# A change to a kernel

A Trainium2 kernel in raw Bass. Each change is traced through the code before it is run; then its result is given, and at the end why.

## The kernel

This version passes the check below. Parts that the changes do not touch are left out, as marked.

~~~python
from contextlib import ExitStack
import concourse.bass as bass
from concourse import mybir
P = 128
ALU = mybir.AluOpType
ACT = mybir.ActivationFunctionType
F32 = mybir.dt.float32
BF16 = mybir.dt.bfloat16
F16 = mybir.dt.float16
I32 = mybir.dt.int32
AX = mybir.AxisListType.X
RMAX = bass.bass_isa.ReduceOp.max
RADD = bass.bass_isa.ReduceOp.add
LN_EPS = 1e-5
EPS = 1e-10
CLIP = 1.0 - 1e-7
NEG_BIG = -9000000000000000.0
GB = 4
SLOTS = 16
BPW = 3
TILES = 5
def gnn_program(nc, x, adj, weight, bias, node_w, edge_w, W1, out):
    N, D = x.shape
    NB = N // P
    NG = NB // GB
    assert NG % 2 == 0 and NG >= 4
    KD = D // P
    DY = D + 1
    DYP = DY + 3
    CH = 512
    NCH = N // CH
    WORK = 30240
    P0_AT = 23500
    KEY = 256
    BITS = N // KEY
    UNITS = 2
    UW = N // UNITS
    GT = GB * TILES
    EW = TILES * P
    EXP = 127 + 8
    MASK = -(1 << 23)
    TPC = CH // P
    table_h = nc.dram_tensor("table_h", [N, D], F32, kind="Internal").ap()
    table_y = nc.dram_tensor("table_y", [N, DYP], F32, kind="Internal").ap()
    rows = lambda t: t.rearrange("(b p) d -> p b d", p=P)
    x_r, out_r, th_r, ty_r = rows(x), rows(out), rows(table_h), rows(table_y)
    with ExitStack() as ctx:
        def sb(name, shape, dt=F32):
            return ctx.enter_context(nc.sbuf_tensor(name, shape, dt))
        def sem(name):
            return ctx.enter_context(nc.semaphore(name))
        bank = [ctx.enter_context(nc.psum_tensor(f"bank{i}", [P, CH], F32)) for i in range(8)]
# ... lines 53 to 55 left out
        w1 = sb("w1", [P, KD, D])
        bias_bc = sb("bias_bc", [P, D])
        eps_t = sb("eps_t", [P, 1])
        GXW = 3 * D // 2
        gx = sb("gx", [P, NB, GXW])
        gx_b = gx[:, :, :].rearrange("p b c -> p (b c)").bitcast(BF16).rearrange("p (b c) -> p b c", b=NB)
        x1 = gx[:, :, 0:D]
# ... lines 63 to 65 left out
        col = sb("col", [P, 24, NB])
        cs = lambda k: col[:, k, :]
        front = sb("front", [P, 3, 2 * GB * D])
        xs = front[:, 0, :].rearrange("p (k b d) -> p k b d", k=2, b=GB)
        hs = front[:, 1, :].rearrange("p (k b d) -> p k b d", k=2, b=GB)
        hT = front[:, 2, :].rearrange("p (k b c n) -> p k b c n", k=2, b=GB, c=KD)
        S1g = sb("S1g", [P, 2, GB])
# ... lines 73 to 75 left out
        rstd = sb("rstd", [P, GB])
        nmr = sb("nmr", [P, GB])
        fs = sb("fs", [P, 4, D])
        work = sb("work", [P, WORK])
        def arena(off, *shape, dt=F32):
            n = 1
            for s in shape:
                n *= s
            words = n if dt == F32 else (n + 1) // 2
            v = work[:, off:off + words]
            if dt != F32:
                v = v.bitcast(dt)
            if len(shape) == 2:
                v = v.rearrange("p (a b) -> p a b", a=shape[0])
            if len(shape) == 3:
                v = v.rearrange("p (a b c) -> p a b c", a=shape[0], b=shape[1])
            return v, off + words
        bar = sem("bar")
        bars = {}
        def barrier(eng):
            n = bars.get(eng, 0) + 1
            bars[eng] = n
            eng.drain().then_inc(bar, 1)
            eng.wait_ge(bar, 5 * n)
        def staged(eng, body):
            def step(n):
                stage = lambda d: (n - d, (n - d) % 2) if 0 <= n - d < NG else None
                body(stage(0), stage(1), stage(2), stage(3))
            for n in range(3):
                step(n)
            with eng.Fori(0, (NG - 3) // 2) as j:
                for k in (0, 1):
                    g = 2 * j + k
                    body((g + 3, 1 - k), (g + 2, k), (g + 1, 1 - k), (g, k))
            for n in range(3 + (NG - 3) // 2 * 2, NG + 3):
                step(n)
        grp = lambda g: bass.ds(g * GB, GB) if not isinstance(g, int) else slice(g * GB, g * GB + GB)
        at = lambda b, n=1: bass.ds(b, n) if not isinstance(b, int) else slice(b, b + n)
        class Front:
            def __init__(self, t):
                self.x_in = [sem(f"{t}_x_in0"), sem(f"{t}_x_in1")]
                self.x_used = sem(f"{t}_x_used")
                self.var = sem(f"{t}_var")
                self.sqrt = sem(f"{t}_sqrt")
                self.rstd = sem(f"{t}_rstd")
                self.h = sem(f"{t}_h")
                self.t = sem(f"{t}_t")
                self.hT = sem(f"{t}_hT")
                self.prod = sem(f"{t}_prod")
                self.prod_used = sem(f"{t}_prod_used")
        f0 = Front("f0")
        f1 = Front("f1")
        def front_stats(d, f, src, g):
            for b in range(GB):
                d.bn_stats(stats[:, b, :], src[:, b, :])
            d.drain()
            for b in range(GB):
                d.bn_aggr(mv[:, b, :], stats[:, b, :])
            d.drain().then_inc(f.var, 1)
        def front_scale(d, f, g):
            d.wait_ge(f.sqrt, g + 1)
            d.reciprocal(rstd[:, :], std[:, :])
            d.drain()
            d.scalar_tensor_tensor(nmr[:, :], mv[:, :, 0], -1.0, rstd[:, :], ALU.mult, ALU.mult)
            d.drain().then_inc(f.rstd, 1)
        def front_std(a, f, g):
            a.wait_ge(f.var, g + 1)
            a.activation(std[:, :], mv[:, :, 1], ACT.Sqrt, bias=eps_t[:, 0:1])
            a.drain().then_inc(f.sqrt, 1)
        def front_norm(a, f, src, g, k):
            a.wait_ge(f.rstd, g + 1)
            a.wait_ge(f.t, GB * (g + 1))
            for b in range(GB):
                a.activation(hs[:, k, b, :], src[:, b, :], ACT.Relu, bias=nmr[:, b:b + 1],
                             scale=rstd[:, b:b + 1]).then_inc(f.h, 1)
        def front_transpose(t, f, g, k):
            t.wait_ge(f.hT, g + 1)
            for b in range(GB):
                t.wait_ge(f.h, GB * g + b + 1)
                for c in range(KD):
                    last = t.transpose(bank[b // 2][:, ((b % 2) * KD + c) * P:((b % 2) * KD + c + 1) * P],
                                       hs[:, k, b, c * P:(c + 1) * P], ident[:, :])
                last.then_inc(f.t, 1)
        def front_hT(d, f, g, k):
            d.wait_ge(f.prod, GB * (g + 1))
            for j in range(GB // 2):
                d.wait_ge(f.t, GB * (g + 2) + 2 * j + 2)
                d.tensor_copy(hT[:, k, 2 * j:2 * j + 2, :, :].rearrange("p b c n -> p (b c n)"), bank[j][:, :])
            d.drain().then_inc(f.hT, 1)
        def front_product(t, f, rhs, n, g, k):
            t.wait_ge(f.hT, g + 2)
            t.wait_ge(f.prod_used, g + 1)
            for b in range(GB):
                for c in range(KD):
                    last = t.matmul(bank[2 + b][:, 0:n], hT[:, k, b, c, :], rhs[:, c, 0:n],
                                    start=(c == 0), stop=(c == KD - 1))
                last.then_inc(f.prod, 1)
        ew, o = arena(P0_AT, KD, D)
        ewT, o = arena(o, KD, D)
# ... lines 175 to 188 left out
        s_red = sem("s_red")
        s_all = sem("s_all")
        s_negmax = sem("s_negmax")
        s_exp = sem("s_exp")
        hn, o = arena(0, NB, D)
        hnT, o = arena(o, KD, N)
        em, o = arena(o, N)
# ... lines 196 to 204 left out
        A = {n: sem("ga_" + n) for n in (
            "hn", "staged", "stage_free", "setT", "setTc", "adj", "x", "done", "gT", "gTc", "scores",
            "masked", "max", "exp", "weights", "pt", "ptc", "agg", "aggc", "aggT", "aggTc", "proj")}
        def ga_sp(e):
            e.dma_start(hn, th_r).then_inc(A["hn"], 16)
            with e.Fori(0, NB) as i:
                e.wait_ge(A["done"], i + 1)
                e.dma_start(ad, adj[bass.ds(i * P, P), :]).then_inc(A["adj"], 16)
                e.dma_start(xr, x[bass.ds(i * P, P), :]).then_inc(A["x"], 16)
            e.wait_ge(A["done"], NB + 1)
        def ga_dve(d):
            d.sem_inc(A["done"], 1)
            d.sem_inc(A["masked"], 2)
            d.wait_ge(A["hn"], 16)
            with d.Fori(0, NB) as t:
                d.wait_ge(A["stage_free"], t + 1)
                d.tensor_copy(stg, hn[:, bass.ds(t, 1), :])
                d.drain().then_inc(A["staged"], 1)
            with d.Fori(0, NB) as i:
                d.wait_ge(A["adj"], 16 * (i + 1))
# ... lines 225 to 375 left out
        L = {n: sem("fa_" + n) for n in (
# ... lines 377 to 424 left out
        def fast_load(e):
            with e.Fori(0, (NB - 2) // 2) as j:
                for n in range(2):
                    for h in range(UNITS):
                        e.wait_ge(L["conv"], 2 * UNITS * j + UNITS * n + h + 1)
                        e.dma_start(adu[:, n, h, :], adj[bass.ds((2 * j + 2 + n) * P, P), h * UW:(h + 1) * UW]) \
                            .then_inc(L["adj"][n][h], 16)
# ... lines 432 to 491 left out
        def fast_pool(p):
            def body(wd, ls, at_, ag_):
                if ls:
                    g, k = ls
                    p.wait_ge(L["agg"], GB * g + 2)
                    p.wait_ge(L["idx"], g + 1)
                    p.sem_inc(s_go, 1)
                    for n in range(GT):
                        if n == GT // 2:
                            p.wait_ge(L["agg"], GB * g + GB)
                            p.sem_inc(s_go, 1)
                        p.indirect_dma_start(gat[:, k, n, :], None, table_h,
                                             bass.IndirectOffsetOnAxis(ix[:, k, n:n + 1], 0)) \
                            .then_inc(L["gat"][k][n // TILES], 16)
                    p.wait_ge(L["x1"], GB * g + GB)
                    p.dma_start(xr2[:, k, :, :], x_r[:, grp(g), :]).then_inc(L["x"], 16)
                    p.wait_ge(L["x"], 16 * (g + 1))
                    for b in range(GB):
                        p.tensor_tensor(xr2[:, k, b, :], xr2[:, k, b, :], bias_bc[:, :], ALU.add)
                    p.drain().then_inc(L["xb"], 1)
            staged(p, body)
        ix = ixf.bitcast(I32)
        def fast_flag(p):
            p.wait_ge(L["flag1"], 1)
            p.partition_all_reduce(badc[:, 1:2], badc[:, 0:1], P, RMAX)
            p.drain()
            p.tensor_copy(flag[:, :], badc[:, 1:2])
            p.drain()
        def general_if(eng, general=None, fast=None):
            f = eng.value_load(flag[0:1, 0:1], min_val=0, max_val=1)
            with eng.If(f > 0):
                if general:
                    general(eng)
                eng.nop()
            with eng.Else():
                if fast:
                    fast(eng)
                eng.nop()
        BY_DVE = GT - 10
        EB = (3, 4, 5)
        def fast_pe(t):
            t.sem_inc(L["pack"], UNITS)
            t.sem_inc(L["agg"], 2 * GB)
            t.sem_inc(L["proj"], 2)
            def body(wd, ls, at_, ag_):
                def pack(u):
                    if wd:
# ... lines 539 to 548 left out
                        last.then_inc(L["pack"], 1)
                def proj(b):
                    if not ag_:
                        return
                    g, k = ag_
                    t.wait_ge(L["aggc"], GB * g + b + 1)
                    if b == 0:
                        t.wait_ge(L["x1"], GB * g + 2 * GB)
                    if b == 2 and at_:
                        t.wait_ge(L["otc"], GB * at_[0] + GB + 1)
                    for c in range(KD):
                        last = t.matmul(bank[7 - b // 2][:, b % 2 * D:(b % 2 + 1) * D], aT[:, b % 2, c, :], w0[:, c, :],
                                        start=(c == 0), stop=(c == KD - 1))
                    last.then_inc(L["proj"], 1)
                def ott(b):
                    if at_:
# ... lines 565 to 676 left out
            d.sem_inc(L["x1"], 2 * GB)
# ... lines 678 to 875 left out
        mx, o = arena(0, NB, D)
        ys, o = arena(o, NB, DYP)
        ys = ys.rearrange("p (g b) d -> p g b d", g=NG)
        sq, o = arena(o, GB, D)
        assert o <= WORK, o
        s_sq = sem("s_sq")
        s_sq1 = sem("s_sq1")
        s_gm = sem("s_gm")
        s_ysz = sem("s_ysz")
        s_ys = [sem("s_ys_act"), sem("s_ys_dve")]
        s_tyo = sem("s_tyo")
        s_asked = sem("s_asked")
        s_answered = sem("s_answered")
        asked, answered = [0], [0]
        def ask(d):
            asked[0] += 1
            d.drain().then_inc(s_asked, 1)
            d.wait_ge(s_answered, asked[0])
        def answer(a, o_, i_, func, then_func=None):
            answered[0] += 1
            a.wait_ge(s_asked, answered[0])
            a.activation(o_, i_, func)
            a.drain().then_inc(s_answered, 1)
            if then_func is not None:
                a.activation(tab[:, :], eps_t[:, :], then_func)
        def then(d, ins):
            d.drain()
        def root(d, i_):
            d.tensor_scalar(i_, i_, EPS * EPS, None, ALU.max)
            ask(d)
# ... lines 906 to 919 left out
        S1, S2, XN, MN, ATH, Z, TH, R, Q, GAM, GR, GM1, T1, T2, T3 = (cs(k) for k in range(15))
        def mobius_dve(d):
            root(d, S1)
            root(d, S2)
            artanh(d, ATH, XN, T1, T2, T3)
            then(d, d.reciprocal(T1, XN))
            then(d, d.tensor_tensor(T1, T1, MN, ALU.mult))
            d.tensor_tensor(Z, T1, ATH, ALU.mult)
            ask(d)
            then(d, d.reciprocal(T1, MN))
            d.tensor_tensor(R, TH, T1, ALU.mult)
            then(d, d.tensor_scalar(T2, MN, EPS, None, ALU.is_gt))
            then(d, d.tensor_tensor(R, R, T2, ALU.mult))
            then(d, d.tensor_tensor(Q, R, R, ALU.mult))
            then(d, d.tensor_tensor(Q, Q, S2, ALU.mult))
            then(d, d.tensor_scalar(Q, Q, -1.0, 1.0, ALU.mult, ALU.add))
            then(d, d.reciprocal(T1, Q))
            then(d, d.tensor_scalar(GAM, T1, 2.0, 1e-15, ALU.mult, ALU.max))
            d.tensor_tensor(GR, GAM, R, ALU.mult)
            then(d, d.tensor_scalar(GM1, GAM, 1.0, None, ALU.subtract))
        def mobius_act(a):
            answer(a, XN, S1, ACT.Sqrt)
            answer(a, MN, S2, ACT.Sqrt, ACT.Ln)
            answer(a, ATH, T2, ACT.Ln, ACT.Tanh)
            answer(a, TH, Z, ACT.Tanh)
        nom, nom_end = arena(0, NB, DY)
# ... lines 946 to 949 left out
        M = {n: sem("gm_" + n) for n in ("y", "adj", "adj_used", "t", "tc", "nom", "nomc", "alpha")}
        def gm_sp(e):
            e.dma_start(yr, ty_r).then_inc(M["y"], 16)
            with e.Fori(0, NB) as i:
                e.wait_ge(M["t"], NCH * (i + 1))
                e.wait_ge(M["alpha"], i + 1)
                e.dma_start(ad2, adj[bass.ds(i * P, P), :]).then_inc(M["adj"], 16)
# ... lines 957 to 996 left out
        def squares(d, n):
            v = nom[:, at(n), 0:D]
            d.scalar_tensor_tensor(fs[:, 0, :], v, 0.0, v, ALU.max, ALU.mult, accum_out=SP[:, at(n)])
            d.scalar_tensor_tensor(fs[:, 1, :], v, 0.0, v, ALU.min, ALU.mult, accum_out=SN[:, at(n)])
# ... lines 1001 to 1013 left out
        F = {n: sem("fm_" + n) for n in (
# ... lines 1015 to 1022 left out
        def fm_pool(p):
            p.iota(iow2, pattern=[[1, EW]], base=0, channel_multiplier=0, allow_small_or_imprecise_dtypes=True)
            p.tensor_copy(idb2, ident[:, :])
            p.drain().then_inc(F["const"], 1)
            with p.Fori(0, NG // 2) as j:
                for k in (0, 1):
                    g = 2 * j + k
                    p.wait_ge(F["idx"], g + 1)
                    p.wait_ge(F["nom"], GB * g + GB)
                    p.sem_inc(s_go, 1)
                    for n in range(GT):
                        p.indirect_dma_start(gt2[:, k, n, :], None, table_y,
                                             bass.IndirectOffsetOnAxis(ix2[:, k, n:n + 1], 0)) \
                            .then_inc(F["gat"][k][n // TILES], 16)
        def fm_dve(d):
            d.sem_inc(F["m"], 2)
            d.wait_ge(F["const"], 1)
            def group(g, k, squared):
                d.wait_ge(F["nom"], GB * g + GB)
                d.tensor_copy(ix2[:, k, :], idx[:, bass.ds(g * GT, GT) if not isinstance(g, int)
                                                else slice(g * GT, (g + 1) * GT)])
                d.tensor_copy(se2[:, k, 0:GB], first_e[:, grp(g)])
                d.tensor_copy(se2[:, k, GB:2 * GB], last_e[:, grp(g)])
                d.drain().then_inc(F["idx"], 1)
                for b in range(GB):
                    d.wait_ge(F["t"], GB * g + b + 1)
                    then(d, d.tensor_scalar(mm1, iow2, se2[:, k, GB + b:GB + b + 1], None, ALU.is_lt))
                    d.scalar_tensor_tensor(mm2[:, b % 2, :], iow2, se2[:, k, b:b + 1], mm1, ALU.is_ge, ALU.mult)
                    d.drain().then_inc(F["m"], 1)
                    if squared:
                        d.wait_ge(F["nomc"], GB * g - GB + b + 3)
                        squares(d, g * GB - GB + b)
            group(0, 0, False)
            group(1, 1, True)
            with d.Fori(0, NG // 2 - 1) as j:
                for k in (0, 1):
                    group(2 * j + 2 + k, k, True)
            for b in range(GB):
                n = NB - GB + b
                d.drain()
                d.wait_ge(F["nomc"], n + 3)
                squares(d, n)
        def fm_pe(t):
            t.sem_inc(F["t"], 2)
            t.sem_inc(F["nom"], 2 * GB)
            t.wait_ge(F["const"], 1)
            with t.Fori(0, NG // 2) as j:
                for k in (0, 1):
                    g = 2 * j + k
                    for b in range(GB):
                        t.wait_ge(F["m"], GB * g + b + 3)
                        t.wait_ge(F["tc"], GB * g + b + 1)
                        tb = bank[6 + b % 2][:, :].bitcast(BF16)
                        for q in range(TILES):
                            last = t.transpose(tb[:, q * P:(q + 1) * P], mm2[:, b % 2, q * P:(q + 1) * P], idb2)
                        last.then_inc(F["t"], 1)
                        t.wait_ge(F["tc"], GB * g + b + 3)
                        t.wait_ge(F["gat"][k][b], 8 * TILES * (g - k) + 16 * TILES)
                        t.wait_ge(F["nomc"], GB * g + b + 1)
                        for q in range(TILES):
                            last = t.matmul(bank[4 + b % 2][:, 0:DY], otf[:, b % 2, q, :],
                                            gt2[:, k, b * TILES + q, 0:DY], start=(q == 0), stop=(q == TILES - 1))
                        last.then_inc(F["nom"], 1)
        def fm_act(a):
            a.sem_inc(F["tc"], 2)
            a.sem_inc(F["nomc"], 2)
            with a.Fori(0, NG // 2) as j:
                for k in (0, 1):
                    g = 2 * j + k
                    for b in range(GB):
                        a.wait_ge(F["t"], GB * g + b + 3)
                        a.wait_ge(F["nom"], GB * g + 2 * GB + b - 1)
                        a.activation(otf[:, b % 2, :, :],
                                     bank[6 + b % 2][:, :].bitcast(BF16)[:, 0:EW].rearrange("p (q n) -> p q n", q=TILES),
                                     ACT.Copy).then_inc(F["tc"], 1)
                        a.wait_ge(F["nom"], GB * g + 2 * GB + b + 1)
                        a.activation(nom[:, at(g * GB + b), :], bank[4 + b % 2][:, 0:DY], ACT.Copy)
                        a.drain().then_inc(F["nomc"], 1)
        S0, DN, RD, S4, WW, NN, TA, SS1, FF, S5, F3, U1, U2, U3, U4, SP, SN = (cs(k) for k in range(17))
        den = nom[:, :, D]
        def midpoint_dve(d):
            d.tensor_tensor(S0, SP, SN, ALU.add)
            then(d, d.tensor_scalar(U1, den, 0.0, None, ALU.is_ge))
            then(d, d.tensor_scalar(U1, U1, 2.0, -1.0, ALU.mult, ALU.add))
            then(d, d.tensor_tensor(DN, den, U1, ALU.mult))
            then(d, d.scalar_tensor_tensor(DN, DN, EPS, U1, ALU.max, ALU.mult))
            then(d, d.reciprocal(RD, DN))
            then(d, d.tensor_tensor(S4, S0, RD, ALU.mult))
            then(d, d.tensor_tensor(S4, S4, RD, ALU.mult))
            then(d, d.tensor_scalar(U1, S4, -1.0, 1.0, ALU.mult, ALU.add))
            d.tensor_scalar(U1, U1, EPS, None, ALU.max)
            ask(d)
            then(d, d.tensor_scalar(U2, U2, 1.0, None, ALU.add))
            then(d, d.reciprocal(WW, U2))
            then(d, d.tensor_tensor(U4, WW, WW, ALU.mult))
            then(d, d.tensor_tensor(U4, U4, S4, ALU.mult))
            then(d, d.tensor_copy(U1, U4))
            root(d, U1)
            artanh(d, TA, NN, U1, U2, U3)
            d.tensor_tensor(TA, TA, alpha[:, :], ALU.mult)
            ask(d)
            then(d, d.reciprocal(U1, NN))
            then(d, d.tensor_tensor(SS1, TA, U1, ALU.mult))
            then(d, d.tensor_tensor(U4, U4, SS1, ALU.mult))
            then(d, d.tensor_tensor(U4, U4, SS1, ALU.mult))
            root(d, U4)
            artanh(d, TA, NN, U1, U2, U3)
            then(d, d.reciprocal(U1, NN))
            then(d, d.tensor_tensor(FF, TA, U1, ALU.mult))
            then(d, d.tensor_tensor(FF, FF, SS1, ALU.mult))
            then(d, d.tensor_tensor(FF, FF, WW, ALU.mult))
            then(d, d.tensor_tensor(FF, FF, RD, ALU.mult))
            then(d, d.tensor_scalar(U1, FF, 0.0, None, ALU.is_ge))
            d.tensor_scalar(U2, U1, -1.0, 1.0, ALU.mult, ALU.add)
            then(d, d.tensor_tensor(S5, SP, U1, ALU.mult))
            then(d, d.tensor_tensor(U2, SN, U2, ALU.mult))
            then(d, d.tensor_tensor(S5, S5, U2, ALU.add))
            then(d, d.tensor_tensor(S5, S5, FF, ALU.mult))
            then(d, d.tensor_tensor(S5, S5, FF, ALU.mult))
            root(d, S5)
            ask(d)
            then(d, d.reciprocal(U1, NN))
            then(d, d.tensor_tensor(F3, TA, U1, ALU.mult))
            then(d, d.tensor_tensor(F3, F3, FF, ALU.mult))
        def midpoint_act(a):
            a.activation(tab[:, :], eps_t[:, :], ACT.Sqrt)
            a.drain()
            answer(a, U2, U1, ACT.Sqrt)
            answer(a, NN, U1, ACT.Sqrt, ACT.Ln)
            answer(a, TA, U2, ACT.Ln, ACT.Tanh)
            answer(a, TA, TA, ACT.Tanh, ACT.Sqrt)
            answer(a, NN, U4, ACT.Sqrt, ACT.Ln)
            answer(a, TA, U2, ACT.Ln, ACT.Sqrt)
            answer(a, NN, S5, ACT.Sqrt, ACT.Tanh)
            answer(a, TA, NN, ACT.Tanh)
        s_u = sem("s_u")
        s_us = sem("s_us")
        s_o = sem("s_o")
        s_out = sem("s_out")
        block = ctx.enter_context(nc.Block())
        @block.sync
        def _(e):
            def load(g, k):
                e.wait_ge(f0.x_used, g + 1)
                e.dma_start(xs[:, k, :, :], x_r[:, grp(g), :]).then_inc(f0.x_in[k], 16)
            load(0, 0)
            e.dma_start(ew, edge_w.rearrange("(c p) d -> p c d", p=P)).then_inc(s_w, 16)
            e.dma_start(nw, node_w.rearrange("(c p) d -> p (c d)", p=P), allow_slow_non_contiguous=True).then_inc(s_w, 16)
            load(1, 1)
            e.dma_start(w0[:, :, :], weight.rearrange("(c p) d -> p c d", p=P)).then_inc(s_w2, 16)
            e.dma_start(w1[:, :, :], W1.rearrange("(c p) d -> p c d", p=P)).then_inc(s_w2, 16)
            e.dma_start(bias_bc[:, :], bias.rearrange("(a d) -> a d", a=1).broadcast_to([P, D])).then_inc(s_w2, 16)
            for n in range(2):
                for h in range(UNITS):
                    e.dma_start(adu[:, n, h, :], adj[n * P:(n + 1) * P, h * UW:(h + 1) * UW]).then_inc(L["adj"][n][h], 16)
            def store(g, k):
                e.wait_ge(f0.h, GB * (g + 1))
                e.dma_start(th_r[:, grp(g), :], hs[:, k, :, :]).then_inc(s_th[k], 16)
            with e.Fori(0, (NG - 2) // 2) as j:
                for k in (0, 1):
                    store(2 * j + k, k)
                    load(2 * j + k + 2, k)
            store(NG - 2, 0)
            store(NG - 1, 1)
            fast_load(e)
            barrier(e)
            general_if(e, ga_sp)
            barrier(e)
            for g in range(NG):
                e.wait_ge(s_ys[g % 2], g // 2 + 1)
                e.dma_start(ty_r[:, grp(g), :], ys[:, g, :, :]).then_inc(s_tyo, 16)
            e.wait_ge(s_tyo, 16 * NG)
            barrier(e)
            general_if(e, gm_sp)
            barrier(e)
            for g in range(NG):
                e.wait_ge(s_o, GB * (g + 1))
                e.dma_start(out_r[:, grp(g), :], x1[:, grp(g), :]).then_inc(s_out, 16)
            e.wait_ge(s_out, 16 * NG)
        @block.gpsimd
        def _(p):
            p.memset(ident[:, :], 0.0)
            p.memset(eps_t[:, :], LN_EPS)
            p.drain()
            p.affine_select(out=ident[:, :], in_=ident[:, :], compare_op=ALU.not_equal, fill=1.0, base=0,
                            pattern=[[-1, P]], channel_multiplier=1)
            p.drain().then_inc(s_ident, 1)
            fast_constants(p)
            def split(g, k):
                for b in (2, 3):
                    p.wait_ge(s_rest, GB * g + b + 1)
                    p.tensor_copy(gx_b[:, at(g * GB + b), D:2 * D], res[:, k, b, :])
                p.drain()
                for b in (2, 3, 0, 1):
                    if b == 0:
                        p.wait_ge(s_mid, g + 1)
                    blk = at(g * GB + b)
                    p.tensor_tensor(gx_b[:, blk, 2 * D:3 * D], res[:, k, b, :], gx_b[:, blk, D:2 * D],
                                    ALU.subtract)
                p.drain().then_inc(s_restfree, 1)
            p.sem_inc(s_restfree, 2)
            with p.Fori(0, NG // 2) as j:
                split(2 * j, 0)
                split(2 * j + 1, 1)
            p.wait_ge(s_red, 1)
            p.partition_all_reduce(cs(1)[:, 0:1], cs(0)[:, 0:1], P, RMAX)
            p.drain().then_inc(s_all, 1)
            p.wait_ge(s_exp, 1)
            p.partition_all_reduce(cs(1)[:, 2:3], cs(0)[:, 2:3], P, RADD)
            p.drain().then_inc(s_all, 1)
            p.wait_ge(s_w2, 48)
            for k in (0, 1):
                p.wait_ge(s_th[k], 16 * NG // 2)
            p.wait_ge(f0.x_used, NG + 2)
            fast_pool(p)
            fast_flag(p)
            barrier(p)
            general_if(p)
            barrier(p)
            p.memset(ys[:, :, :, D:DYP], 0.0)
            p.drain().then_inc(s_ysz, 1)
            barrier(p)
            general_if(p, None, fm_pool)
            barrier(p)
        @block.scalar
        def _(a):
            a.sem_inc(f0.x_used, 2)
            a.wait_ge(s_ident, 1)
            def first(st, nm, tr, pd):
                def hi(b):
                    if pd:
                        g, k = pd
                        a.wait_ge(f0.prod, GB * (g + 2) + b + 1)
                        a.activation(gx_b[:, at(g * GB + b), 0:D], bank[2 + b][:, 0:D], ACT.Copy).then_inc(s_hi, 1)
                hi(0)
                if nm:
                    g, k = nm
                    if not isinstance(g, int) or g >= 2:
                        a.wait_ge(s_th[k], 8 * (g - k))
                    front_norm(a, f0, xs[:, k, :, :], g, k)
                    a.drain().then_inc(f0.x_used, 1)
                hi(1)
                if st:
                    front_std(a, f0, st[0])
                hi(2)
                hi(3)
                if pd:
                    g, k = pd
                    for b in (0, 1):
                        a.wait_ge(s_rest, GB * g + b + 1)
                        a.activation(gx_b[:, at(g * GB + b), D:2 * D], res[:, k, b, :], ACT.Copy)
                    a.drain().then_inc(s_mid, 1)
            staged(a, first)
            fast_act(a)
            barrier(a)
            general_if(a, ga_act)
            barrier(a)
            def second(st, nm, tr, pd):
                def mx_out(b):
                    if pd:
                        g, k = pd
                        a.wait_ge(f1.prod, GB * (g + 2) + b + 1)
                        a.activation(mx[:, at(g * GB + b), :], bank[2 + b][:, 0:D], ACT.Copy)
                        a.activation(fs[:, b % 2, :], bank[2 + b][:, 0:D], ACT.Square,
                                     accum_out=S2[:, at(g * GB + b)])
                        if b % 2:
                            a.drain()
                mx_out(0)
                if nm:
                    g, k = nm
                    if not isinstance(g, int) or g >= 2:
                        a.wait_ge(s_sq1, g - 1)
                    front_norm(a, f1, x1[:, grp(g), :], g, k)
                mx_out(1)
                if st:
                    front_std(a, f1, st[0])
                mx_out(2)
                mx_out(3)
                if pd:
                    a.sem_inc(f1.prod_used, 1)
            a.sem_inc(f1.prod_used, 1)
            staged(a, second)
            a.drain().then_inc(s_sq, 1)
            mobius_act(a)
            a.wait_ge(s_gm, 1)
            a.wait_ge(s_ysz, 1)
            for g in range(0, NG, 2):
                for b in range(GB):
                    n = g * GB + b
                    a.activation(ys[:, g, b, 0:D], mx[:, n, :], ACT.Copy, scale=GR[:, n:n + 1])
                a.activation(ys[:, g, :, D], GM1[:, g * GB:g * GB + GB], ACT.Copy)
                a.drain().then_inc(s_ys[0], 1)
            barrier(a)
            general_if(a, gm_act, fm_act)
            barrier(a)
            midpoint_act(a)
            a.wait_ge(s_u, 1)
            for n in range(NB):
                a.activation(nom[:, n, 0:D], nom[:, n, 0:D], ACT.Relu, scale=F3[:, n:n + 1]).then_inc(s_us, 1)
        @block.tensor
        def _(t):
            for f in (f0, f1):
                t.sem_inc(f.t, 2 * GB)
                t.sem_inc(f.prod, 2 * GB)
            t.wait_ge(s_ident, 1)
            t.wait_ge(s_w, 32)
            for r in range(KD):
                for c in range(KD):
                    last = t.transpose(bank[6][:, (c * KD + r) * P:(c * KD + r + 1) * P],
                                       ew[:, r, c * P:(c + 1) * P], ident[:, :])
            last.then_inc(s_ewT, 1)
            t.wait_ge(s_ewTc, 1)
            for r in range(KD):
                for c in range(KD):
                    last = t.matmul(bank[7][:, r * D:(r + 1) * D], ewT[:, c, r * P:(r + 1) * P], ewT[:, c, :],
                                    start=(c == 0), stop=(c == KD - 1))
            last.then_inc(s_eet, 1)
            t.wait_ge(s_eet, 2)
            def front_pe(f, rhs, n):
                def steps(st, nm, tr, pd):
                    if tr:
                        front_transpose(t, f, *tr)
                    if pd:
                        front_product(t, f, rhs, n, *pd)
                return steps
            staged(t, front_pe(f0, rhs_g, DY))
            t.wait_ge(s_hi, NB)
            t.wait_ge(f0.prod_used, NG + 1)
            t.wait_ge(s_w2, 48)
            fast_pe(t)
            barrier(t)
            general_if(t, ga_pe)
            barrier(t)
            staged(t, front_pe(f1, w1, D))
            barrier(t)
            general_if(t, gm_pe, fm_pe)
            barrier(t)
        @block.vector
        def _(d):
            for f in (f0, f1):
                d.sem_inc(f.hT, 1)
            d.sem_inc(f0.prod_used, 1)
            def first(st, nm, tr, pd):
                def rest(b):
                    if pd:
                        g, k = pd
                        if b == 0:
                            d.wait_ge(s_restfree, g + 1)
                        d.wait_ge(s_hi, GB * g + b + 1)
                        d.tensor_tensor(res[:, k, b, :], bank[2 + b][:, 0:D], gx_b[:, at(g * GB + b), 0:D],
                                        ALU.subtract).then_inc(s_rest, 1)
                        d.tensor_copy(logit[:, at(g * GB + b)], bank[2 + b][:, D:DY])
                if tr:
                    front_hT(d, f0, *tr)
                if nm:
                    front_scale(d, f0, nm[0])
                rest(0)
                if st:
                    g, k = st
                    d.wait_ge(f0.x_in[k], 8 * (g - k) + 16)
                    front_stats(d, f0, xs[:, k, :, :], g)
                rest(1)
                rest(2)
                rest(3)
                if pd:
                    d.drain().then_inc(f0.prod_used, 1)
                if nm and not tr:
                    d.wait_ge(s_ewT, 1)
                    d.tensor_copy(ewT.rearrange("p a b -> p (a b)"), bank[6][:, :])
                    d.drain().then_inc(s_ewTc, 1)
                    d.wait_ge(s_eet, 1)
                    d.tensor_copy(rhs_g[:, :, 0:D], bank[7][:, :].rearrange("p (a b) -> p a b", a=KD))
                    d.tensor_copy(rhs_g[:, :, D], nw)
                    d.drain().then_inc(s_eet, 1)
            staged(d, first)
            d.tensor_reduce(cs(0)[:, 0:1], logit[:, :], AX, ALU.max)
            d.drain().then_inc(s_red, 1)
            fast_dve(d)
            barrier(d)
            general_if(d, ga_dve)
            barrier(d)
            def second(st, nm, tr, pd):
                if tr:
                    front_hT(d, f1, *tr)
                if nm:
                    front_scale(d, f1, nm[0])
                if st:
                    front_stats(d, f1, x1[:, grp(st[0]), :], st[0])
                if tr:
                    g, k = tr
                    for b in range(GB):
                        d.tensor_tensor_reduce(out=sq[:, b, :], in0=hs[:, k, b, :], in1=hs[:, k, b, :], scale=1.0,
                                               scalar=0.0, op0=ALU.mult, op1=ALU.add,
                                               accum_out=S1g[:, k, b:b + 1])
                    d.drain()
                    d.tensor_copy(S1[:, grp(g)], S1g[:, k, :])
                    d.drain().then_inc(s_sq1, 1)
            staged(d, second)
            d.wait_ge(s_sq, 1)
            mobius_dve(d)
            d.drain().then_inc(s_gm, 1)
            d.wait_ge(s_ysz, 1)
            for g in range(1, NG, 2):
                for b in range(GB):
                    n = g * GB + b
                    d.tensor_scalar(ys[:, g, b, 0:D], mx[:, n, :], GR[:, n:n + 1], None, ALU.mult)
                d.tensor_copy(ys[:, g, :, D], GM1[:, g * GB:g * GB + GB])
                d.drain().then_inc(s_ys[1], 1)
            barrier(d)
            general_if(d, gm_dve, fm_dve)
            barrier(d)
            midpoint_dve(d)
            d.drain().then_inc(s_u, 1)
            for n in range(NB):
                d.wait_ge(s_us, n + 1)
                d.tensor_tensor(x1[:, n, :], nom[:, n, 0:D], x1[:, n, :], ALU.add).then_inc(s_o, 1)
_INS = ['x', 'adj', 'L0_gnn_weight', 'L0_gnn_bias', 'L0_gnn_node_w', 'L0_gnn_edge_w', 'L1_gnn_W']
def kernel(**inputs):
    import numpy as np
    import concourse.bacc as bacc
    from concourse.bass_utils import run_bass_kernel_spmd
    nc = bacc.Bacc("TRN2", target_bir_lowering=False, num_devices=1)
    arrays, args = {}, []
    for name in _INS:
        a = np.ascontiguousarray(inputs[name])
        arrays[f"in_{name}"] = a
        args.append(nc.dram_tensor(f"in_{name}", a.shape, mybir.dt.from_np(a.dtype), kind="ExternalInput").ap())
    out = nc.dram_tensor("out_0", inputs['x'].shape, F32, kind="ExternalOutput").ap()
    gnn_program(nc, *args, out)
    return run_bass_kernel_spmd(nc, [arrays], core_ids=[0]).results[0]["out_0"]
~~~

## The check

Each version is built for the chip and then run in the instruction-level simulator with its race detector on. The run must end, and the outputs must be finite and agree with the reference within bounds. A version can fail by a data race, a semaphore race, a deadlock, NaN or inf, wrong values, a read of memory that it has not written, or a refusal by the build. The simulator fills memory that was never written with NaN and refuses most reads of bytes that still belong to an earlier tile. The race detector takes semaphore waits and drains, with what follows from them, as order. Queue order serves between TensorE's matmuls and transposes, except in the row-tile case below; on another engine it does not order a compute instruction's write after an earlier compute instruction's read, whatever the distance. It also counts as data races, when nothing orders them, two engines on one PSUM bank and 32-partition quadrant, reads included; two matmuls from different row tiles of one tiling mode into one bank and quadrant; and two Pool instructions in which different Q7 cores both read or both write the same 16 partitions, the cores being counted from each operand's start partition. A wait on an engine's compute instruction covers its earlier compute instructions. Most reads of SBUF or PSUM bytes last written under another tensor's name are refused, padding included.

## Change 1, to the kernel above

~~~diff
--- before.py
+++ after.py
@@ -113,8 +113,6 @@
         at = lambda b, n=1: bass.ds(b, n) if not isinstance(b, int) else slice(b, b + n)
         class Front:
             def __init__(self, t):
-                self.x_in = [sem(f"{t}_x_in0"), sem(f"{t}_x_in1")]
-                self.x_used = sem(f"{t}_x_used")
                 self.var = sem(f"{t}_var")
                 self.sqrt = sem(f"{t}_sqrt")
                 self.rstd = sem(f"{t}_rstd")
@@ -123,8 +121,26 @@
                 self.hT = sem(f"{t}_hT")
                 self.prod = sem(f"{t}_prod")
                 self.prod_used = sem(f"{t}_prod_used")
+                self.all = [self.var, self.sqrt, self.rstd, self.h, self.t, self.hT, self.prod, self.prod_used]
+        class Back:
+            def __init__(self, t):
+                self.front = Front(t + "f")
+                self.sq = sem(f"{t}_sq")
+                self.sq1 = sem(f"{t}_sq1")
+                self.gm = sem(f"{t}_gm")
+                self.ysz = sem(f"{t}_ysz")
+                self.ys = [sem(f"{t}_ys_act"), sem(f"{t}_ys_dve")]
+                self.tyo = sem(f"{t}_tyo")
+                self.u = sem(f"{t}_u")
+                self.us = sem(f"{t}_us")
+                self.o = sem(f"{t}_o")
+                self.out = sem(f"{t}_out")
+                self.all = [*self.front.all, self.sq, self.sq1, self.gm, self.ysz, *self.ys, self.tyo, self.u, self.us,
+                            self.o, self.out]
         f0 = Front("f0")
-        f1 = Front("f1")
+        f0.x_in = [sem("f0_x_in0"), sem("f0_x_in1")]
+        f0.x_used = sem("f0_x_used")
+        bf = Back("bk")
         def front_stats(d, f, src, g):
             for b in range(GB):
                 d.bn_stats(stats[:, b, :], src[:, b, :])
@@ -189,6 +205,7 @@
         s_red = sem("s_red")
         s_all = sem("s_all")
         s_negmax = sem("s_negmax")
+        s_flag = sem("s_flag")
         s_exp = sem("s_exp")
         hn, o = arena(0, NB, D)
         hnT, o = arena(o, KD, N)
@@ -516,16 +533,17 @@
             p.partition_all_reduce(badc[:, 1:2], badc[:, 0:1], P, RMAX)
             p.drain()
             p.tensor_copy(flag[:, :], badc[:, 1:2])
-            p.drain()
-        def general_if(eng, general=None, fast=None):
+            p.drain().then_inc(s_flag, 1)
+        def general_path(eng, *parts):
+            eng.wait_ge(s_flag, 1)
             f = eng.value_load(flag[0:1, 0:1], min_val=0, max_val=1)
             with eng.If(f > 0):
-                if general:
-                    general(eng)
+                for part in parts:
+                    barrier(eng)
+                    if part:
+                        part(eng)
                 eng.nop()
             with eng.Else():
-                if fast:
-                    fast(eng)
                 eng.nop()
         BY_DVE = GT - 10
         EB = (3, 4, 5)
@@ -878,12 +896,6 @@
         ys = ys.rearrange("p (g b) d -> p g b d", g=NG)
         sq, o = arena(o, GB, D)
         assert o <= WORK, o
-        s_sq = sem("s_sq")
-        s_sq1 = sem("s_sq1")
-        s_gm = sem("s_gm")
-        s_ysz = sem("s_ysz")
-        s_ys = [sem("s_ys_act"), sem("s_ys_dve")]
-        s_tyo = sem("s_tyo")
         s_asked = sem("s_asked")
         s_answered = sem("s_answered")
         asked, answered = [0], [0]
@@ -1024,6 +1036,7 @@
             p.iota(iow2, pattern=[[1, EW]], base=0, channel_multiplier=0, allow_small_or_imprecise_dtypes=True)
             p.tensor_copy(idb2, ident[:, :])
             p.drain().then_inc(F["const"], 1)
+            p.wait_ge(bf.tyo, 16 * NG)
             with p.Fori(0, NG // 2) as j:
                 for k in (0, 1):
                     g = 2 * j + k
@@ -1155,10 +1168,110 @@
             answer(a, TA, U2, ACT.Ln, ACT.Sqrt)
             answer(a, NN, S5, ACT.Sqrt, ACT.Tanh)
             answer(a, TA, NN, ACT.Tanh)
-        s_u = sem("s_u")
-        s_us = sem("s_us")
-        s_o = sem("s_o")
-        s_out = sem("s_out")
+        def table_sp(e, B):
+            for g in range(NG):
+                e.wait_ge(B.ys[g % 2], g // 2 + 1)
+                e.dma_start(ty_r[:, grp(g), :], ys[:, g, :, :]).then_inc(B.tyo, 16)
+        def out_sp(e, B):
+            for g in range(NG):
+                e.wait_ge(B.o, GB * (g + 1))
+                e.dma_start(out_r[:, grp(g), :], x1[:, grp(g), :]).then_inc(B.out, 16)
+            e.wait_ge(B.out, 16 * NG)
+        def table_pool(p, B):
+            p.memset(ys[:, :, :, D:DYP], 0.0)
+            p.drain().then_inc(B.ysz, 1)
+        def second_act(a, B):
+            f = B.front
+            def second(st, nm, tr, pd):
+                def mx_out(b):
+                    if pd:
+                        g, k = pd
+                        a.wait_ge(f.prod, GB * (g + 2) + b + 1)
+                        a.activation(mx[:, at(g * GB + b), :], bank[2 + b][:, 0:D], ACT.Copy)
+                        a.activation(fs[:, b % 2, :], bank[2 + b][:, 0:D], ACT.Square,
+                                     accum_out=S2[:, at(g * GB + b)])
+                        if b % 2:
+                            a.drain()
+                mx_out(0)
+                if nm:
+                    g, k = nm
+                    if not isinstance(g, int) or g >= 2:
+                        a.wait_ge(B.sq1, g - 1)
+                    front_norm(a, f, x1[:, grp(g), :], g, k)
+                mx_out(1)
+                if st:
+                    front_std(a, f, st[0])
+                mx_out(2)
+                mx_out(3)
+                if pd:
+                    a.sem_inc(f.prod_used, 1)
+            a.sem_inc(f.prod_used, 1)
+            staged(a, second)
+            a.drain().then_inc(B.sq, 1)
+            mobius_act(a)
+            a.wait_ge(B.gm, 1)
+            a.wait_ge(B.ysz, 1)
+            for g in range(0, NG, 2):
+                for b in range(GB):
+                    n = g * GB + b
+                    a.activation(ys[:, g, b, 0:D], mx[:, n, :], ACT.Copy, scale=GR[:, n:n + 1])
+                a.activation(ys[:, g, :, D], GM1[:, g * GB:g * GB + GB], ACT.Copy)
+                a.drain().then_inc(B.ys[0], 1)
+        def out_act(a, B):
+            midpoint_act(a)
+            a.wait_ge(B.u, 1)
+            for n in range(NB):
+                a.activation(nom[:, n, 0:D], nom[:, n, 0:D], ACT.Relu, scale=F3[:, n:n + 1]).then_inc(B.us, 1)
+        def second_pe(t, B):
+            f = B.front
+            t.sem_inc(f.t, 2 * GB)
+            t.sem_inc(f.prod, 2 * GB)
+            staged(t, front_pe(f, w1, D)(t))
+        def second_dve(d, B):
+            f = B.front
+            d.sem_inc(f.hT, 1)
+            def second(st, nm, tr, pd):
+                if tr:
+                    front_hT(d, f, *tr)
+                if nm:
+                    front_scale(d, f, nm[0])
+                if st:
+                    front_stats(d, f, x1[:, grp(st[0]), :], st[0])
+                if tr:
+                    g, k = tr
+                    for b in range(GB):
+                        d.tensor_tensor_reduce(out=sq[:, b, :], in0=hs[:, k, b, :], in1=hs[:, k, b, :], scale=1.0,
+                                               scalar=0.0, op0=ALU.mult, op1=ALU.add,
+                                               accum_out=S1g[:, k, b:b + 1])
+                    d.drain()
+                    d.tensor_copy(S1[:, grp(g)], S1g[:, k, :])
+                    d.drain().then_inc(B.sq1, 1)
+            staged(d, second)
+            d.wait_ge(B.sq, 1)
+            mobius_dve(d)
+            d.drain().then_inc(B.gm, 1)
+            d.wait_ge(B.ysz, 1)
+            for g in range(1, NG, 2):
+                for b in range(GB):
+                    n = g * GB + b
+                    d.tensor_scalar(ys[:, g, b, 0:D], mx[:, n, :], GR[:, n:n + 1], None, ALU.mult)
+                d.tensor_copy(ys[:, g, :, D], GM1[:, g * GB:g * GB + GB])
+                d.drain().then_inc(B.ys[1], 1)
+        def out_dve(d, B):
+            midpoint_dve(d)
+            d.drain().then_inc(B.u, 1)
+            for n in range(NB):
+                d.wait_ge(B.us, n + 1)
+                d.tensor_tensor(x1[:, n, :], nom[:, n, 0:D], x1[:, n, :], ALU.add).then_inc(B.o, 1)
+        def front_pe(f, rhs, n):
+            def steps(t):
+                def body(st, nm, tr, pd):
+                    if tr:
+                        front_transpose(t, f, *tr)
+                    if pd:
+                        front_product(t, f, rhs, n, *pd)
+                return body
+            return steps
         block = ctx.enter_context(nc.Block())
         @block.sync
         def _(e):
@@ -1185,20 +1298,16 @@
             store(NG - 2, 0)
             store(NG - 1, 1)
             fast_load(e)
-            barrier(e)
-            general_if(e, ga_sp)
-            barrier(e)
-            for g in range(NG):
-                e.wait_ge(s_ys[g % 2], g // 2 + 1)
-                e.dma_start(ty_r[:, grp(g), :], ys[:, g, :, :]).then_inc(s_tyo, 16)
-            e.wait_ge(s_tyo, 16 * NG)
-            barrier(e)
-            general_if(e, gm_sp)
-            barrier(e)
-            for g in range(NG):
-                e.wait_ge(s_o, GB * (g + 1))
-                e.dma_start(out_r[:, grp(g), :], x1[:, grp(g), :]).then_inc(s_out, 16)
-            e.wait_ge(s_out, 16 * NG)
+            table_sp(e, bf)
+            out_sp(e, bf)
+            def table(e):
+                table_sp(e, bf)
+                e.wait_ge(bf.tyo, 16 * NG)
+            def back_again(e):
+                for used in bf.all:
+                    e.sem_clear(used)
+                ga_sp(e)
+            general_path(e, back_again, table, gm_sp, lambda e: out_sp(e, bf))
         @block.gpsimd
         def _(p):
             p.memset(ident[:, :], 0.0)
@@ -1236,14 +1345,9 @@
             p.wait_ge(f0.x_used, NG + 2)
             fast_pool(p)
             fast_flag(p)
-            barrier(p)
-            general_if(p)
-            barrier(p)
-            p.memset(ys[:, :, :, D:DYP], 0.0)
-            p.drain().then_inc(s_ysz, 1)
-            barrier(p)
-            general_if(p, None, fm_pool)
-            barrier(p)
+            table_pool(p, bf)
+            fm_pool(p)
+            general_path(p, None, lambda p: table_pool(p, bf), None, None)
         @block.scalar
         def _(a):
             a.sem_inc(f0.x_used, 2)
@@ -1274,56 +1378,15 @@
                     a.drain().then_inc(s_mid, 1)
             staged(a, first)
             fast_act(a)
-            barrier(a)
-            general_if(a, ga_act)
-            barrier(a)
-            def second(st, nm, tr, pd):
-                def mx_out(b):
-                    if pd:
-                        g, k = pd
-                        a.wait_ge(f1.prod, GB * (g + 2) + b + 1)
-                        a.activation(mx[:, at(g * GB + b), :], bank[2 + b][:, 0:D], ACT.Copy)
-                        a.activation(fs[:, b % 2, :], bank[2 + b][:, 0:D], ACT.Square,
-                                     accum_out=S2[:, at(g * GB + b)])
-                        if b % 2:
-                            a.drain()
-                mx_out(0)
-                if nm:
-                    g, k = nm
-                    if not isinstance(g, int) or g >= 2:
-                        a.wait_ge(s_sq1, g - 1)
-                    front_norm(a, f1, x1[:, grp(g), :], g, k)
-                mx_out(1)
-                if st:
-                    front_std(a, f1, st[0])
-                mx_out(2)
-                mx_out(3)
-                if pd:
-                    a.sem_inc(f1.prod_used, 1)
-            a.sem_inc(f1.prod_used, 1)
-            staged(a, second)
-            a.drain().then_inc(s_sq, 1)
-            mobius_act(a)
-            a.wait_ge(s_gm, 1)
-            a.wait_ge(s_ysz, 1)
-            for g in range(0, NG, 2):
-                for b in range(GB):
-                    n = g * GB + b
-                    a.activation(ys[:, g, b, 0:D], mx[:, n, :], ACT.Copy, scale=GR[:, n:n + 1])
-                a.activation(ys[:, g, :, D], GM1[:, g * GB:g * GB + GB], ACT.Copy)
-                a.drain().then_inc(s_ys[0], 1)
-            barrier(a)
-            general_if(a, gm_act, fm_act)
-            barrier(a)
-            midpoint_act(a)
-            a.wait_ge(s_u, 1)
-            for n in range(NB):
-                a.activation(nom[:, n, 0:D], nom[:, n, 0:D], ACT.Relu, scale=F3[:, n:n + 1]).then_inc(s_us, 1)
+            a.wait_ge(L["proj"], GB * NG + 2)
+            second_act(a, bf)
+            fm_act(a)
+            out_act(a, bf)
+            general_path(a, ga_act, lambda a: second_act(a, bf), gm_act, lambda a: out_act(a, bf))
         @block.tensor
         def _(t):
-            for f in (f0, f1):
-                t.sem_inc(f.t, 2 * GB)
-                t.sem_inc(f.prod, 2 * GB)
+            t.sem_inc(f0.t, 2 * GB)
+            t.sem_inc(f0.prod, 2 * GB)
             t.wait_ge(s_ident, 1)
             t.wait_ge(s_w, 32)
             for r in range(KD):
@@ -1338,29 +1401,17 @@
                                     start=(c == 0), stop=(c == KD - 1))
             last.then_inc(s_eet, 1)
             t.wait_ge(s_eet, 2)
-            def front_pe(f, rhs, n):
-                def steps(st, nm, tr, pd):
-                    if tr:
-                        front_transpose(t, f, *tr)
-                    if pd:
-                        front_product(t, f, rhs, n, *pd)
-                return steps
-            staged(t, front_pe(f0, rhs_g, DY))
+            staged(t, front_pe(f0, rhs_g, DY)(t))
             t.wait_ge(s_hi, NB)
             t.wait_ge(f0.prod_used, NG + 1)
             t.wait_ge(s_w2, 48)
             fast_pe(t)
-            barrier(t)
-            general_if(t, ga_pe)
-            barrier(t)
-            staged(t, front_pe(f1, w1, D))
-            barrier(t)
-            general_if(t, gm_pe, fm_pe)
-            barrier(t)
+            second_pe(t, bf)
+            fm_pe(t)
+            general_path(t, ga_pe, lambda t: second_pe(t, bf), gm_pe, None)
         @block.vector
         def _(d):
-            for f in (f0, f1):
-                d.sem_inc(f.hT, 1)
+            d.sem_inc(f0.hT, 1)
             d.sem_inc(f0.prod_used, 1)
             def first(st, nm, tr, pd):
                 def rest(b):
@@ -1398,44 +1449,10 @@
             d.tensor_reduce(cs(0)[:, 0:1], logit[:, :], AX, ALU.max)
             d.drain().then_inc(s_red, 1)
             fast_dve(d)
-            barrier(d)
-            general_if(d, ga_dve)
-            barrier(d)
-            def second(st, nm, tr, pd):
-                if tr:
-                    front_hT(d, f1, *tr)
-                if nm:
-                    front_scale(d, f1, nm[0])
-                if st:
-                    front_stats(d, f1, x1[:, grp(st[0]), :], st[0])
-                if tr:
-                    g, k = tr
-                    for b in range(GB):
-                        d.tensor_tensor_reduce(out=sq[:, b, :], in0=hs[:, k, b, :], in1=hs[:, k, b, :], scale=1.0,
-                                               scalar=0.0, op0=ALU.mult, op1=ALU.add,
-                                               accum_out=S1g[:, k, b:b + 1])
-                    d.drain()
-                    d.tensor_copy(S1[:, grp(g)], S1g[:, k, :])
-                    d.drain().then_inc(s_sq1, 1)
-            staged(d, second)
-            d.wait_ge(s_sq, 1)
-            mobius_dve(d)
-            d.drain().then_inc(s_gm, 1)
-            d.wait_ge(s_ysz, 1)
-            for g in range(1, NG, 2):
-                for b in range(GB):
-                    n = g * GB + b
-                    d.tensor_scalar(ys[:, g, b, 0:D], mx[:, n, :], GR[:, n:n + 1], None, ALU.mult)
-                d.tensor_copy(ys[:, g, :, D], GM1[:, g * GB:g * GB + GB])
-                d.drain().then_inc(s_ys[1], 1)
-            barrier(d)
-            general_if(d, gm_dve, fm_dve)
-            barrier(d)
-            midpoint_dve(d)
-            d.drain().then_inc(s_u, 1)
-            for n in range(NB):
-                d.wait_ge(s_us, n + 1)
-                d.tensor_tensor(x1[:, n, :], nom[:, n, 0:D], x1[:, n, :], ALU.add).then_inc(s_o, 1)
+            second_dve(d, bf)
+            fm_dve(d)
+            out_dve(d, bf)
+            general_path(d, ga_dve, lambda d: second_dve(d, bf), gm_dve, lambda d: out_dve(d, bf))
 _INS = ['x', 'adj', 'L0_gnn_weight', 'L0_gnn_bias', 'L0_gnn_node_w', 'L0_gnn_edge_w', 'L1_gnn_W']
 def kernel(**inputs):
     import numpy as np
~~~

### Trace

1. The hunks in order.
 - `Front` loses `x_in` and `x_used` and gains `all`. A new `Back` bundles the second half's semaphores. `f0` gets `x_in`/`x_used` back, and `f1` becomes `bf.front`.
 - `s_flag` is added.
 - `fast_flag` increments `s_flag`. `general_if` becomes `general_path`, which waits on it and puts its barriers inside the `If`.
 - The old `s_sq` ... `s_tyo` semaphores are removed.
 - `fm_pool` gains `p.wait_ge(bf.tyo, 16 * NG)`.
 - `s_u` to `s_out` are removed. `table_sp`, `out_sp`, `table_pool`, `second_*` and `out_*` become functions, and `front_pe` moves out of the tensor block.
 - All five engine bodies now run the fast path, the second half, fm and the output straight through with no barrier, then call `general_path`.

2. Sizes. The two-block transpose into one 512-column bank gives KD = 2 and D = 256, so DY = 257 and DYP = 260. N is not printed; NB = 32 and NG = 8 serve below. `mx` is words 0..8192, `ys` 8192..16512, `sq` 16512..17536 and `nom` 0..8224. So `nom` covers `mx` and the first 32 words of `ys`. The barriers used to separate those uses.

3. Can `fm_act` write `nom` while DVE still reads `mx`, or while a store of `ys` group 0 is in flight? The write waits `a.wait_ge(F["nom"], GB * g + 2 * GB + b + 1)`: 9 at the first trip. PE seeds 8, so one real `F["nom"]` is needed. PE reaches it after `t.wait_ge(F["gat"][k][b], ...)`, which is 80 for g = 0. Pool issues those gathers only after `bf.tyo` reaches 128. Eight stores add 16 each, so 128 is the full sum and every store has landed. Each store followed `B.ys`, incremented on a drain after the `mx` reads. Closed by the new wait.

4. `table_y` written by SP and gathered by Pool: the same wait orders all eight stores before the first gather. The Trainium skill's DMA page says only the full completion count means all data landed; 16*NG is the full count, so sharing one semaphore does no harm here.

5. PSUM in the second half. `second_pe` uses banks 0-1 for transposes and 2-5 for products. Its first transpose waits `f.hT` 1 (seeded by DVE) and `f.h` 1 from ACT. That `h` needs `rstd` from DVE, which comes after `fast_dve` in DVE program order. ACT's own fast reads precede `h`. So PE writes bank 0 only after both readers have finished the fast part.

6. PSUM in fm. Transposes go to banks 6 and 7, after `t.wait_ge(F["m"], GB * g + b + 3)`: 3 against a seed of 2, so DVE must already be in `fm_dve`. The fast `proj` used banks 7 and 6; DVE, whose `sem_inc(L["x1"], 2 * GB)` marks it as the x1 producer, is past that, and ACT's order came through the second half. Matmuls go to banks 4 and 5, where ACT read products in `mx_out`; the gather wait on `tyo` follows those reads. At b = 2 and at the last trip, `F["nomc"]` orders reuse of bank 4 as before.

7. ACT's first writes in the second half. `a.wait_ge(L["proj"], GB * NG + 2)` is 34 against a seed of 2 plus 32 increments. `front_std` then waits `var`, and `front_norm` waits `rstd`, both from DVE after the fast part. For `hs`, the earlier stores to `table_h` were awaited by Pool through `s_th` before the gathers, and the gathers feed PE and hence DVE. The write to `mx` additionally waits `f.prod` of group 0. Nothing of the fast path on PE or DVE remains.

8. Column scratch. `S2 = cs(1)` was written by Pool's all-reduces long before. `GR`/`GM1` are read by ACT before its `ys` increments; `midpoint_dve` overwrites cs(10) and cs(11) only after `nomc`, hence after `tyo`. `SP`/`SN` are cs(15)/cs(16), outside mobius's 0..14. `fs` is written by ACT in `mx_out` and by DVE in `squares`, which waits `nomc`.

9. Could the engines deadlock? DVE and ACT wait `B.ysz`, given by `table_pool` ahead of the new `tyo` wait. DVE's `fm_dve` waits `F["const"]`, also given before that wait. SP's `table_sp` needs only `B.ys`. Pool's path to `table_pool` needs `flag1`, which in the passing code came before the first barrier. `F["idx"]` for g = 0 needs `F["nom"]` 4, met by the seed of 8; g = 1 needs 8, met too. Output: `u`, then `us`, then `o`, then SP. No cycle.

10. Ask/answer counts. `asked` and `answered` are Python counters. Emission order on both engines is mobius then midpoint for the fast run, and again inside the `If`. The fast run always happens, so the later numbers continue correctly.

11. `general_path`. All five engines pass four parts, so `bar` reaches 20 in step if taken. The flag is read after `s_flag` 1, incremented on a drain after the copy. The clears run after the first barrier and before the second; the `ga_*` parts between them have left-out lines, but the `bf` semaphores are named only in the second-half helpers and in `fm_pool`'s wait, outside `ga_*`'s printed lines. For clean inputs the branch is not taken. `out_sp` fully awaits `B.out` before it.

12. Names. `second_pe` uses `front_pe`, defined a little later but before the call. `front_pe(...)(t)` returns the four-argument body that `staged` wants. `f0.x_in` is set before `load`. No use of `f1`, `s_ys` or `s_tyo` remains in printed lines.

13. The early Pool writes. `p.memset(ys[:, :, :, D:DYP], 0.0)` now runs straight after `fast_flag`, and `fm_pool` writes `iow2` and `idb2` next. Do these bytes still serve the fast path? Pool's last wait on `L["x1"]`, at 32 against a seed of 8, covers only 24 of 32 blocks, so groups 6 and 7 may still be aggregating. The one remaining order is `p.wait_ge(L["flag1"], 1)`. Where DVE raises `flag1`, and which fast buffers lie at 8192..16512, are in left-out lines. If `flag1` follows DVE's last x1 block, then every `proj`, `agg` and gather read is behind it. No printed line contradicts that.

14. The fm scratch (`iow2`, `mm1`, `mm2`, `otf`, `ix2`, `se2`) is placed in left-out lines. Of these, `iow2`/`idb2` would clash if they lay on `ys`, and `mm1`, `otf` likewise while stores run. If `gt2` (2*20*260 = 10400 words, taken as F32) stood first at 8224, it would end at 18624, past `ys` and `sq`, and would be filled only after `tyo`. The placement stays unknown.

15. Weighing. Every printed handoff that lost a barrier is closed by a data chain, chiefly through `bf.tyo`. The riskiest new access is Pool's early memset of `ys`, closed only by `p.wait_ge(L["flag1"], 1)`, with the scratch placement next. Should either fail, a data race would be met first. The forecast is a pass, with a real share left for a race.

Verdict before the run: it passes the check (chance of passing: 67 in 100).

### Result

The version failed with a data race.

~~~text
RaceCondition: Single-core race (core 0)
READ(col) without proper synchronization with prior op WRITE(col) which is DVE instruction #1616, but this READ is only synchronized with DVE instructions through #1615.
Prior Instruction I-9252 : DVE TensorScalarPtr wait:S[fm_nomc]>=34 out=[dt.float32@fs_set:[[1024, 128], [1, 256]], dt.float32@col_set+511:[[768, 128], [1, 1]]] in=[dt.float32@work_set+7967:[[30240, 128], [1, 256]], 0, dt.float32@work_set+7967:[[30240, 128], [1, 256]]] op0=AluOpType.max reverse0=False op1=AluOpType.mult reverse1=False apply_transpose=False is_tensor_scalar_addr=False is_scalar_tensor_tensor=True is_tensor_tensor_scan=False negate_second_output=False 
Current Instruction I-9254 : DVE TensorTensor out=[dt.float32@col_set:[[768, 128], [1, 32]]] in=[dt.float32@col_set+480:[[768, 128], [1, 32]], dt.float32@col_set+512:[[768, 128], [1, 32]]] op=AluOpType.add 
~~~

## Trying a fix

I-9252 is the first instruction of `squares(d, n)` for the last block: 7967 is 31*257, so it reads `nom` block 31, and col+511 is column 31 of `SP` (15*32+31). I-9254 is the first instruction of `midpoint_dve`, `S0 = SP + SN`, reading from col+480 and col+512. Both are DVE, and `fm_dve` drains before each tail `squares` call but not after the last. Formerly the `barrier(d)` before `midpoint_dve` supplied that drain; the change replaced it by calling `out_dve(d, bf)` straight after `fm_dve(d)`. The `SN` write beside it is equally open. A repair must complete both accumulator writes before the add. A drain at the head of `midpoint_dve` does so. ACT's neighbouring joint needs none, since each `fm_act` block ends with a drain.

~~~diff
--- before.py
+++ after.py
@@ -1115,4 +1115,5 @@
         den = nom[:, :, D]
         def midpoint_dve(d):
+            d.drain()
             d.tensor_tensor(S0, SP, SN, ALU.add)
             then(d, d.tensor_scalar(U1, den, 0.0, None, ALU.is_ge))
~~~

The drain orders both `SP` and `SN` of block 31 before the add, and all earlier DVE accesses before the midpoint scratch is overwritten. It touches no semaphore and no space, so no count changes and no deadlock is added. ACT's reads of `GR` and `GM1` precede `F["nomc"]`. The second half and fm had largely run before the message; what remains is the midpoint and output, whose printed handoffs hold, plus the untaken branch. A hidden later race is the small remaining risk. Chance of passing: 86 in 100.

The patched version passed the check.

The pass confirms that the drain at the head of `midpoint_dve` cures the fault; the patched version was not run on a chip. It changes the order of the program: both accumulator writes finish before the add. The whole change stays, and no overlap between engines is given up. Inside the `If`, `barrier(eng)` already drains before `out_dve`, so there the new drain repeats it. The end of `fm_dve` would serve without that repetition.

## Why change 1 failed

The rule is the check's: drains and waits order DVE against itself, its queue does not. Before the change, `eng.drain().then_inc(bar, 1)` inside `barrier` protected these lines.

For the chip, the Trainium skill's VectorE page gives measured stale same-engine reads, but one intervening op removed them. The `SN` op stands between the named pair. The `SN` write directly precedes its read; whether that goes stale was not run.

The trace in hindsight. Step 8 was the place. It noted `SP`/`SN` as "cs(15)/cs(16), outside mobius's 0..14", which tests only for overlap, and never asked what orders their last write before `midpoint_dve` reads them. Steps 3 to 7 followed handoffs between engines, and none of them checked DVE against itself. Step 15's "Every printed handoff that lost a barrier is closed by a data chain" was therefore false.

The printed code showed it: `barrier` begins with `eng.drain()`, so each removed `barrier(d)` also removed a drain. `mobius_dve` shows the habit that was missing here, with `then` after a write that the next op reads.

The risks in steps 13 and 14, the early `ys` memset and the fm scratch, are unchanged in the patched version and were not reported there.

To carry over. When a change removes a barrier that contains a drain, check each engine against itself too: the accesses before the removed line, `accum_out` writes included, against later accesses to the same bytes on the same engine, where either of the two is a write. Each such pair of compute instructions off TensorE still needs a drain or a wait between them. For such a pair of compute instructions, queue order serves in this check only between TensorE's matmuls and transposes, and not in the row-tile case.
